# A change to a kernel

A Trainium2 kernel in raw Bass. Each change is traced through the code before it is run; then its result is given, and at the end why.

## The inputs

From the reference program:

~~~python
kernel_name = 'mk_adj_resnorm_d2_adj_r2_df4b3c'
_drawn_inputs = setup_inputs
def setup_inputs(seed: int=0):
    np.random.seed(seed)
    _w = jnp.asarray
    def _rec_inputs():
        import jax
        import jax.numpy as jnp
        _gk = jax.random.key(seed)
        x = -0.0002928 + 1 * jax.random.normal(jax.random.fold_in(_gk, 1), (4096, 256), jnp.float32)
        _a = jax.random.bernoulli(jax.random.fold_in(_gk, 2), 0.00195312, (4096, 4096))
        adj = _a.astype(jnp.int32)
        return (x, adj)
    x, adj = _rec_inputs()
    def _L0_gnn_setup():
        import jax, jax.numpy as jnp
        import numpy as np
        EPS = 1e-08
        key = jax.random.key(seed)
        k1, k2, k3 = jax.random.split(key, 3)
        N, IN_DIM, OUT_DIM = (4096, 256, 256)
        h = jax.random.normal(k1, (N, IN_DIM), dtype=jnp.float32)
        adj = jax.random.randint(k2, (N, N), 0, 2, dtype=jnp.int32)
        W = jax.random.normal(k3, (OUT_DIM, IN_DIM), dtype=jnp.float32) * (1.0 / np.sqrt(IN_DIM))
        return {'h': h, 'adj': adj, 'W': W}
    _L0_gnn_all = _L0_gnn_setup()
    _L0_gnn_in = {k: v for k, v in _L0_gnn_all.items() if k in ('W',)}
    del _L0_gnn_all
    def _L1_gnn_setup():
        import jax, jax.numpy as jnp
        import numpy as np
        N, D_IN, D_OUT = (4096, 256, 256)
        key = jax.random.key(seed)
        ks = jax.random.split(key, 8)
        scale_in = 1.0 / np.sqrt(D_IN)
        scale_cat = 1.0 / np.sqrt(2 * D_OUT)
        return {'x': jax.random.normal(ks[0], (N, D_IN), dtype=jnp.float32), 'adj': jax.random.randint(ks[1], (N, N), 0, 2, dtype=jnp.int32), 'W_self': jax.random.uniform(ks[2], (D_IN, D_OUT), jnp.float32, -scale_in, scale_in), 'b_self': jax.random.uniform(ks[3], (D_OUT,), jnp.float32, -scale_in, scale_in), 'W_nb': jax.random.uniform(ks[4], (D_IN, D_OUT), jnp.float32, -scale_in, scale_in), 'b_nb': jax.random.uniform(ks[5], (D_OUT,), jnp.float32, -scale_in, scale_in), 'W_comb': jax.random.uniform(ks[6], (2 * D_OUT, D_OUT), jnp.float32, -scale_cat, scale_cat), 'b_comb': jax.random.uniform(ks[7], (D_OUT,), jnp.float32, -scale_cat, scale_cat)}
    _L1_gnn_all = _L1_gnn_setup()
    _L1_gnn_in = {k: v for k, v in _L1_gnn_all.items() if k in ('W_self', 'b_self', 'W_nb', 'b_nb', 'W_comb', 'b_comb')}
    del _L1_gnn_all
    return {'x': x, 'adj': adj, 'L0_gnn_W': _L0_gnn_in['W'], 'L1_gnn_W_self': _L1_gnn_in['W_self'], 'L1_gnn_b_self': _L1_gnn_in['b_self'], 'L1_gnn_W_nb': _L1_gnn_in['W_nb'], 'L1_gnn_b_nb': _L1_gnn_in['b_nb'], 'L1_gnn_W_comb': _L1_gnn_in['W_comb'], 'L1_gnn_b_comb': _L1_gnn_in['b_comb']}
def setup_inputs(seed=0):
    import zlib
    import numpy as np
    out = dict(_drawn_inputs(seed))
    spreads = {}
    factors = {'L1_gnn_b_self': 6.224, 'L1_gnn_b_nb': 5.27, 'L1_gnn_b_comb': 3.169}
    for name, (base, spread) in spreads.items():
        noise = np.random.default_rng([zlib.crc32(name.encode()), seed]).standard_normal(out[name].shape)
        drawn = base * np.exp(spread * noise) if base else spread * noise
        out[name] = jnp.asarray(drawn.astype(out[name].dtype))
    for name, factor in factors.items():
        out[name] = (out[name] * factor).astype(out[name].dtype)
    return out
~~~

## The kernel

This version passes the check below. Parts that the changes do not touch are left out, as marked.

~~~python
import concourse.bass as bass
from concourse import mybir
from contextlib import ExitStack
import math
N, D, P = 4096, 256, 128
KD = D // P
NT = N // P
SUB = 4
SW = SUB * P
NS = N // SW
BITS = 8
NC = NT // BITS
UNITS = BITS // 2
UPS = NC * UNITS
QUARTER = N // 4
VW = 2 * D + 2
LOW = D + 2
# ... lines 18 to 21 left out
X1_SCALE = 2048.0
MASK_ONE = 2.0
EXP_BIAS = -1.0 + 13.0 * math.log(2.0)
def gnn_kernel(nc, x, adj, w0, w_self, b_self, w_nb, b_nb, w_comb, b_comb, out):
# ... lines 26 to 28 left out
    ds = bass.ds
    ctx = ExitStack()
    with ctx:
# ... lines 32 to 35 left out
        X = sb("X", [P, NT, D], f32)
        similar = sb("similar", [P, 2, KD, N], f16)
        values = sb("values", [P, NT, VW], f16)
# ... lines 39 to 48 left out
        M1 = sb("M1", [P, KD, D], f32)
        M2 = sb("M2", [P, KD, D], f32)
        bias = sb("bias", [P, D], f32)
        ident32 = sb("ident32", [P, P], f32)
# ... lines 53 to 56 left out
        bcol = sb("bcol", [P, 2 * KD], f32)
        norm2 = sb("norm2", [P, NT], f32)
        rnorm = sb("rnorm", [P, SUB], f32)
        mixed = sb("mixed", [P, SUB, D], f32)
# ... lines 61 to 71 left out
        stage = sb("stage", [P, SUB, D], f32)
        Wh = words[:, :, :, :].rearrange("p s c w -> p (s c w)").bitcast(f32).rearrange(
            "p (t d) -> p t d", d=D)
# ... lines 75 to 81 stand in the diff
        bcomb_in = wst[:, 6, :]
        bcast = wstT[:, 6:8, :].rearrange("p a (b n) -> p (a b) n", n=P)
        mask_flat = mask[:, :, :].rearrange("p b w -> p (b w)")
        xT = mask_flat[:, 0:4 * SW].bitcast(f32).rearrange("p (t k n) -> p t k n", t=SUB, k=KD)
        unit = mask_flat[:, 4 * SW:8 * SW].bitcast(f16).rearrange("p (h t d) -> p h t d", h=2, t=SUB)
# ... lines 87 to 92 stand in the diff
        feat = late[:, 2048:3072].rearrange("p (t d) -> p t d", d=D)
        result = late[:, 3072:4096].rearrange("p (t d) -> p t d", d=D)
# ... lines 95 to 101 stand in the diff
        consts, staged, ln_done = sem("consts"), sem("staged"), sem("layernorm_done")
        pool_step = sem("pool_step")
        w_t, w_tc = sem("w_transposed"), sem("w_copied")
        bc_done, fused, fused_copied = sem("bias_columns"), sem("weights_fused"), sem("fused_copied")
        xt_done, xt_copied = sem("x_transposed"), sem("x_copied")
        wh_done, wh_copied, sq_done = sem("wh_done"), sem("wh_copied"), sem("squares_done")
        n2_done, rn_done = sem("norm2_done"), sem("rnorm_done")
        unit_hi, unit_done = sem("unit_high"), sem("unit_done")
        ut_done, ut_copied = sem("unit_transposed"), sem("unit_copied")
# ... lines 111 to 120 left out
        sims, exps, highs, lows, masked, attended = (
            sem("sims"), sem("exps"), sem("highs"), sem("lows"), sem("masked"), sem("attended"))
# ... lines 123 to 126 left out
        x1_hi, x1_split = sem("x1_high"), sem("x1_split")
# ... lines 128 to 134 left out
        def since(eng, s, v):
            if not (isinstance(v, int) and v <= 0):
                eng.wait_ge(s, v)
        def pair_of(k):
            return UNITS - 1 - k % UNITS
# ... lines 140 to 143 left out
        def units_computed(s):
            return sum(1 for k in range(UNITS) if computed(s, k))
        def computed_before(s, c, k):
            return NC * sum(units_computed(i) for i in range(s)) + units_computed(s) * c + k
        def unit_at(s, c, k):
            return UPS * s + UNITS * c + k
        def quarter(tile, r):
            return 4 * tile + r + 1
        @block.sync
# ... lines 153 to 158 stand in the diff
                             adj[ds(tile * P, P), r * QUARTER:(r + 1) * QUARTER]).then_inc(adj_ready[r % 2], 16)
# ... lines 160 to 170 stand in the diff
                    since(sp, sims, unit_at(s, c, k) - 1)
                    sp.wait_ge(kept_done[s], 16 * NC * s)
                    sp.dma_start(mirror_in[:, k % 2, kk, :, :, :],
                                 kept[b, ds(c, 1), s, :, :, :, :].rearrange("o p t h n -> (o p) t h n")).then_inc(
                                     mirror_ready[b], 16)
            def keep_exps(s, c, k):
                for kk in computed(s, k):
                    b = 2 * pair_of(k) + kk
                    if b > s:
                        sp.wait_ge(lows, computed_before(s, c, k) + 1)
                        sp.dma_start(kept[s, :, b, :, ds(c, 1), :, :].rearrange("t p o h n -> p t (o h n)"),
                                     exps_split[:, k % 2, kk, :, :, :].rearrange("p t h n -> p t (h n)")).then_inc(
                                         kept_done[b], 16)
            def traffic(s, c):
                end = isinstance(c, int) and c == NC - 1
                for k in range(UNITS):
                    if k + 2 < UNITS:
# ... lines 188 to 192 left out
                    if s + 1 < NS and not (s + 2 == NS and end and k >= 2):
                        next_adj(SUB * (s + 1) + c, k)
# ... lines 195 to 199 left out
            def stage_x1(s):
                sp.dma_start(stage[:, :, :], X[:, ds(s * SUB, SUB), :]).then_inc(staged, 16)
            def store(s):
                sp.wait_ge(ln_done, NS + s + 1)
                sp.dma_start(out[ds(s * SW, SW), :].rearrange("(t p) d -> p t d", p=P),
                             result).then_inc(stored, 16)
            sp.wait_ge(ln_done, NS)
            stage_x1(0)
            with sp.Fori(1, NS) as s:
                sp.wait_ge(x1t_done, s)
# ... lines 210 to 212 left out
            sp.wait_ge(stored, 16 * NS)
        @block.gpsimd
        def _(pool):
# ... lines 216 to 221 left out
            for t, one in ((ident32, 1.0), (ident16, 1.0), (identb, 1.0), (diag2, MASK_ONE)):
                last = nc.gpsimd.affine_select(out=t[:], in_=t[:], compare_op=ALU.not_equal, fill=one, base=0,
                                               pattern=[[-1, P]], channel_multiplier=1)
            last.then_inc(consts, 1)
            with pool.Fori(0, NS) as g:
# ... lines 227 to 234 left out
            with pool.Fori(0, 2 * NS) as at:
                pool.wait_ge(var_done, at + 1)
# ... lines 237 to 239 left out
        def _(pe):
            pe.wait_ge(consts, 1)
            pe.wait_ge(w_in, 16 * 3)
            for i, w in enumerate((w0_in, wself_in, wnb_in)):
                for ko in range(KD):
                    for ki in range(KD):
# ... lines 246 to 263 stand in the diff
                for t in range(SUB):
                    for k in range(KD):
                        at = (t * KD + k) * P
                        last = nc.tensor.transpose(ps_flat[:, at:at + P],
                                                   stage[:, t, k * P:(k + 1) * P], ident32[:])
                last.then_inc(xt_done, 1)
            def project(g):
                pe.wait_ge(xt_copied, g + 1)
                since(pe, wh_copied, g)
                for t in range(SUB):
                    for k in range(KD):
                        last = nc.tensor.matmul(ps_flat[:, 1024 + t * D:1024 + (t + 1) * D], xT[:, t, k, :],
                                                w0T[:, k, :], start=(k == 0), stop=(k == KD - 1))
                last.then_inc(wh_done, 1)
            def transpose_unit(g):
                pe.wait_ge(unit_done, g + 1)
                since(pe, ut_copied, g)
                dst = ps_flat[:, 3072:4096].bitcast(f16)
                for h in range(2):
                    for k in range(KD):
                        for t in range(SUB):
                            at = (h * KD + k) * SW + t * P
# ... lines 286 to 292 stand in the diff
            with pe.Fori(1, NS - 1) as g:
                transpose_x(g + 1)
                project(g)
# ... lines 296 to 301 stand in the diff
                since(pe, masked, n - 1)
                for kk in mirrored(s, k):
                    b = 2 * pair_of(k) + kk
                    pe.wait_ge(mirror_ready[b], 16 * (NC * (s - b - 1) + c + 1))
                    dst = sim_ps[k % 2][:, kk * SW:(kk + 1) * SW].bitcast(f16)
                    for h in range(2):
                        for t in range(SUB):
                            at = h * SW + t * P
                            last = nc.tensor.transpose(dst[:, at:at + P], mirror_in[:, k % 2, kk, t, h, :], ident16[:])
                for kk in computed(s, k):
                    jb = NC * (2 * pair_of(k) + kk) + c
                    terms = [(hj, hi, d) for hj, hi in ((0, 0), (0, 1), (1, 0)) for d in range(KD)]
                    for i, (hj, hi, d) in enumerate(terms):
                        last = nc.tensor.matmul(sim_ps[k % 2][:, kk * SW:(kk + 1) * SW],
                                                similar[:, hj, d, ds(jb * P, P)],
                                                similar[:, hi, d, s * SW:(s + 1) * SW],
                                                start=(i == 0), stop=(i == len(terms) - 1))
                last.then_inc(sims, 1)
            def attend(s, c, k):
                n = unit_at(s, c, k)
                first = isinstance(c, int) and c == 0 and k == 0
                end = isinstance(c, int) and c == NC - 1 and k == UNITS - 1
                pe.wait_ge(masked, n + 1)
                if first:
                    since(pe, attn_read, s)
                for kk in range(2):
                    jb = NC * (2 * pair_of(k) + kk) + c
                    row = values[:, ds(jb, 1), :].rearrange("p o w -> p (o w)")
                    for t in range(SUB):
                        hi = Ph[:, k, kk, t * P:(t + 1) * P]
                        lo = Pl[:, k, kk, t * P:(t + 1) * P]
                        nc.tensor.matmul(out_ps[:, t, 0:D + 1], hi, row[:, 0:D + 1],
                                         start=first and kk == 0, stop=False, skip_group_check=True)
                        nc.tensor.matmul(out_ps[:, t, 0:D], hi, row[:, LOW:LOW + D],
                                         start=False, stop=False, skip_group_check=True)
                        last = nc.tensor.matmul(out_ps[:, t, 0:D + 1], lo, row[:, 0:D + 1],
                                                start=False, stop=end and kk == 1, skip_group_check=True)
# ... lines 339 to 361 stand in the diff
                    attend(s, 0, q - 2)
                with pe.Fori(1, NC) as c:
                    for q in range(UNITS):
                        similarities(s, c, q)
                        attend(s, c - 1 if q < 2 else c, (q - 2) % UNITS)
            for s in range(NS):
# ... lines 368 to 378 stand in the diff
                            at = (LOW if h else 0) + k * P
                            last = nc.tensor.matmul(ps[:, k, :],
                                                    x1s[:, ds(jb, 1), at:at + P].rearrange("p o n -> p (o n)"),
                                                    mask16[:, b, :],
                                                    start=first and b == 0 and h == 0,
                                                    stop=end and b == BITS - 1 and h == 1, skip_group_check=True)
                    last.then_inc(mask_used, 1)
            def transpose_x1(s):
                since(pe, x1t_copied, s)
                pe.wait_ge(staged, 16 * (NS + s + 1))
                for t in range(SUB):
                    for k in range(KD):
                        at = 1024 + (t * KD + k) * P
                        last = nc.tensor.transpose(
                            ps_flat[:, at:at + P],
                            stage[:, t, k * P:(k + 1) * P], ident32[:])
                last.then_inc(x1t_done, 1)
            def features(s):
                pe.wait_ge(x1t_copied, s + 1)
                pe.wait_ge(agg_copied, 2 * s + 2)
                since(pe, feat_sum, s)
                for t in range(SUB):
                    for k in range(KD):
                        nc.tensor.matmul(ps[:, 4 + t, 0:D], x1T[:, t, k, :], M1[:, k, :],
                                         start=(k == 0), stop=(k == KD - 1))
                    for k in range(KD):
                        last = nc.tensor.matmul(ps[:, 4 + t, D:2 * D], aggT[:, k, t * P:(t + 1) * P], M2[:, k, :],
                                                start=(k == 0), stop=(k == KD - 1))
                last.then_inc(feat_done, 1)
# ... lines 408 to 423 stand in the diff
                layer_tile(s, False)
            features(NS - 1)
        @block.scalar
        def _(act):
# ... lines 428 to 431 left out
            act.dma_start(wcomb_in, rows(w_comb)).then_inc(wc_in, 16)
            for i, b in enumerate((b_self, b_nb)):
                for k in range(KD):
                    act.dma_start(bcol[:, KD * i + k:KD * i + k + 1],
                                  b[k * P:(k + 1) * P].rearrange("(p o) -> p o", o=1)).then_inc(wc_in, 16)
# ... lines 437 to 445 stand in the diff
                nc.scalar.copy(wh, ps_flat[:, 1024:2048].rearrange("p (t d) -> p t d", d=D)).then_inc(wh_copied, 1)
                act.wait_ge(wh_copied, g + 1)
                for t in range(SUB):
                    last = nc.scalar.activation(sign_junk[:, t * D:(t + 1) * D],
                                                Wh[:, ds(g * SUB + t, 1), :].rearrange("p o d -> p (o d)"),
                                                ACT.Square, accum_out=norm2[:, ds(g * SUB + t, 1)])
                last.then_inc(sq_done, 1)
            def keep_unit(g):
                act.wait_ge(ut_done, g + 1)
                nc.scalar.copy(similar[:, :, :, ds(g * SW, SW)].rearrange("p h k n -> p (h k) n"),
                               ps_flat[:, 3072:4096].bitcast(f16).rearrange("p (a n) -> p a n", a=2 * KD)).then_inc(
                                   ut_copied, 1)
            def count_degree(tile, r, squared=None):
                act.wait_ge(bits_done, quarter(tile, r))
                act.wait_ge(sq_done, NS if squared is None else squared)
                since(act, deg_done, quarter(tile, r) - 1)
# ... lines 462 to 492 stand in the diff
                nc.scalar.activation(values[:, ds(g * SUB, SUB), 0:D], Wh[:, ds(g * SUB, SUB), :], ACT.Copy,
                                     scale=big[:, 2:3]).then_inc(vh_done, 1)
            def unit_exps(s, c, k):
# ... lines 496 to 499 left out
                z = sim_ps[k % 2][:, kks[0] * SW:2 * SW]
                act.wait_ge(sims, unit_at(s, c, k) + 1)
                nc.scalar.activation(z, z, ACT.Exp, bias=exp_bias[:], scale=1.0 / SIM_SCALE ** 2).then_inc(exps, 1)
                act.wait_ge(exps, f + 1)
                since(act, masked, unit_at(s, c, k) - 1)
                for sp_, cp in (((s, c),) if k >= 2 else ((s, c - 1),)):
                    if isinstance(cp, int) and cp < 0:
                        sp_, cp = s - 1, NC - 1
                    if sp_ >= 0:
                        for kk in computed(sp_, k + 2):
                            b = 2 * pair_of(k + 2) + kk
                            if b > sp_:
                                act.wait_ge(kept_done[b], 16 * (NC * sp_ + cp + 1))
                nc.scalar.copy(exps_split[:, k % 2, kks[0]:2, :, 0, :].rearrange("p k t n -> p (k t) n"),
                               z.rearrange("p (t n) -> p t n", n=P)).then_inc(highs, 1)
            def iteration(s, c):
                for k in range(UNITS):
                    unit_exps(s, c, k)
                    if s + 1 < NS:
                        count_degree(SUB * (s + 1) + c, k)
            for s in range(NS):
                act.wait_ge(words_t, s + 1)
                if s == 0:
                    act.wait_ge(vl_done, NS)
                nc.scalar.copy(words[:, s, :, :].rearrange("p c w -> p (c w)"), word_ps).then_inc(words_stored, 1)
# ... lines 525 to 530 stand in the diff
                nc.scalar.mul(aggT[:, 0, :], ps[:, 0, :], 1.0 / (MASK_ONE * X1_SCALE)).then_inc(agg_copied, 1)
                act.wait_ge(x1t_done, s + 1)
                nc.scalar.copy(x1T, ps_flat[:, 1024:2048].rearrange("p (t k n) -> p t k n", t=SUB, k=KD)).then_inc(
                    x1t_copied, 1)
# ... lines 535 to 549 stand in the diff
                since(dve, wh_done, g)
                nc.vector.tensor_copy(xT, ps_flat[:, 0:1024].rearrange("p (t k n) -> p t k n", t=SUB, k=KD)).then_inc(
                    xt_copied, 1)
            def guard_norms(g):
                dve.wait_ge(sq_done, g + 1)
                since(dve, unit_done, g)
                nc.vector.tensor_scalar(rnorm[:], norm2[:, ds(g * SUB, SUB)], EPS_SIM, 1.0 / SIM_SCALE ** 2,
                                        ALU.add, ALU.mult).then_inc(n2_done, 1)
            def split_units(g):
                dve.wait_ge(rn_done, g + 1)
                since(dve, ut_done, g)
                for t in range(SUB):
                    row = Wh[:, ds(g * SUB + t, 1), :].rearrange("p o d -> p (o d)")
                    last = nc.vector.tensor_scalar(unit[:, 0, t, :], row, rnorm[:, t:t + 1], None, ALU.mult)
                last.then_inc(unit_hi, 1)
                dve.wait_ge(unit_hi, g + 1)
                for t in range(SUB):
                    row = Wh[:, ds(g * SUB + t, 1), :].rearrange("p o d -> p (o d)")
                    last = nc.vector.scalar_tensor_tensor(unit[:, 1, t, :], row, rnorm[:, t:t + 1],
                                                          unit[:, 0, t, :], ALU.mult, ALU.subtract)
                last.then_inc(unit_done, 1)
            def pack(tile, r):
                m = quarter(tile, r)
                dve.wait_ge(adj_ready[r % 2], 16 * (2 * tile + r // 2) + 16)
                since(dve, deg_done, m - 2)
                since(dve, pairs_done, m - 2)
                for i in range(2):
                    last = nc.vector.tensor_scalar(bits[:, r % 2, i * SW:(i + 1) * SW],
                                                   adj_in[:, r % 2, i * SW:(i + 1) * SW],
                                                   0, float(2 ** (2 * r + i)), ALU.is_gt, ALU.mult)
                last.then_inc(bits_done, 1)
                dve.wait_ge(bits_done, m)
                since(dve, sums_done, 3 * tile + r - 1)
                nc.vector.tensor_tensor(out=pair[:, r % 2, :], in0=bits[:, r % 2, 0:SW],
                                        in1=bits[:, r % 2, SW:2 * SW], op=ALU.add).then_inc(pairs_done, 1)
                dve.wait_ge(pairs_done, m)
            def add_pair(s, t, r):
                tile = SUB * s + t
                if r == 0:
                    return
                if r == 1:
                    since(dve, words_t, s)
                row = row_words[:, ds(t, 1), :].rearrange("p o w -> p (o w)")
                if r > 1:
                    dve.wait_ge(sums_done, 3 * tile + r - 1)
# ... lines 595 to 600 stand in the diff
                split_units(g)
            def group_and_words(g):
                copy_xt(g + 1)
                for r in range(4):
                    pack(g - (NS - SUB - 1), r)
                    add_pair(0, g - (NS - SUB - 1), r)
                    if r == 1:
                        guard_norms(g)
                split_units(g)
            group_and_words(NS - SUB - 1)
            with dve.Fori(NS - SUB, NS - 1) as g:
# ... lines 612 to 617 stand in the diff
            nc.vector.tensor_scalar(big[:, 0:1], big[:, 0:1], EPS_SIM, None, ALU.add).then_inc(max_done, 1)
            dve.wait_ge(scale_done, 1)
            nc.vector.tensor_scalar(big[:, 2:3], big[:, 2:3], VAL_TOP, None, ALU.mult)
            nc.vector.tensor_scalar(big[:, 3:4], big[:, 3:4], 1.0 / VAL_TOP, None, ALU.mult).then_inc(vscale_done, 1)
            dve.wait_ge(vscale_done, 1)
            with dve.Fori(0, NS) as g:
                dve.wait_ge(vh_done, g + 1)
                nc.vector.scalar_tensor_tensor(values[:, ds(g * SUB, SUB), LOW:LOW + D], Wh[:, ds(g * SUB, SUB), :],
                                               big[:, 2:3], values[:, ds(g * SUB, SUB), 0:D],
                                               ALU.mult, ALU.subtract).then_inc(vl_done, 1)
            def unpack(s, c):
                since(dve, masked, UPS * s + UNITS * c)
                w = words[:, s, ds(c, 1), :].rearrange("p a w -> p (a w)")
                for b in range(BITS):
# ... lines 632 to 634 left out
                dve.wait_ge(unpacked, NC * s + c + 1)
                own = mask16[:, s, ds(c * P, P)]
                nc.vector.tensor_tensor(out=own, in0=own, in1=diag2[:], op=ALU.max).then_inc(diag_done, 1)
                dve.wait_ge(diag_done, NC * s + c + 1)
            def unit_low(s, c, k):
# ... lines 640 to 645 left out
                nc.vector.tensor_tensor(out=split[:, :, 1, :], in0=z, in1=split[:, :, 0, :],
                                        op=ALU.subtract).then_inc(lows, 1)
            def unit_mask(s, c, k):
# ... lines 649 to 667 left out
                last.then_inc(masked, 1)
            def read_attention(s):
                dve.wait_ge(attended, UPS * (s + 1))
                since(dve, attn_read, s)
                since(dve, ln_done, s)
                nc.vector.reciprocal(rsum[:], out_ps[:, :, D]).then_inc(rs_done, 1)
                dve.wait_ge(rs_done, s + 1)
                nc.vector.tensor_scalar(rsum[:], rsum[:], big[:, 3:4], None, ALU.mult).then_inc(rs_scaled, 1)
                dve.wait_ge(rs_scaled, s + 1)
                for t in range(SUB):
                    row = X[:, ds(SUB * s + t, 1), :].rearrange("p o d -> p (o d)")
                    last = nc.vector.scalar_tensor_tensor(mixed[:, t, :], out_ps[:, t, 0:D], rsum[:, t:t + 1], row,
                                                          ALU.mult, ALU.add)
                last.then_inc(attn_read, 1)
            def moments_of(tiles, at):
# ... lines 683 to 686 left out
                dve.wait_ge(st_done, at + 1)
                even, odd = stats[:, :, 0:3], stats[:, :, 3:6]
                nc.vector.tensor_tensor(out=mean_sum[:], in0=even[:, :, 1], in1=odd[:, :, 1], op=ALU.add)
                nc.vector.tensor_tensor(out=mean_gap[:], in0=even[:, :, 1], in1=odd[:, :, 1], op=ALU.subtract)
                nc.vector.tensor_tensor(out=squares[:], in0=even[:, :, 2], in1=odd[:, :, 2],
                                        op=ALU.add).then_inc(parts_done, 1)
                dve.wait_ge(parts_done, 2 * at + 1)
                nc.vector.tensor_scalar(mean[:], mean_sum[:], 0.5, None, ALU.mult)
                nc.vector.tensor_tensor(out=gap2[:], in0=mean_gap[:], in1=mean_gap[:], op=ALU.mult)
                nc.vector.tensor_scalar(squares[:], squares[:], 1.0 / D, EPS_LN, ALU.mult, ALU.add).then_inc(
                    parts_done, 1)
                dve.wait_ge(parts_done, 2 * at + 2)
                nc.vector.scalar_tensor_tensor(rstd[:], gap2[:], 0.25, squares[:], ALU.mult, ALU.add).then_inc(
                    var_done, 1)
            def normalise(dst, tiles, at):
                dve.wait_ge(rstd_done, at + 1)
                for t in range(SUB):
                    last = nc.vector.tensor_scalar(dst(t), tiles(t), mean[:, t:t + 1], rstd[:, t:t + 1],
                                                   ALU.subtract, ALU.mult)
                last.then_inc(ln_done, 1)
            def x_tile(s):
                return lambda t: X[:, ds(SUB * s + t, 1), :].rearrange("p o d -> p (o d)")
            def mixed_tile(t):
                return mixed[:, t, :]
            def iteration(s, c, finish):
# ... lines 712 to 724 stand in the diff
                    if finish and k == 3:
                        normalise(x_tile(s - 1), mixed_tile, s - 1)
            for s in range(NS):
                dve.wait_ge(words_stored, s + 1)
                iteration(s, 0, s > 0)
                with dve.Fori(1, NC) as c:
                    iteration(s, c, False)
            def unpack_late(s, c, begin):
                w = words[:, ds(s, 1), ds(c, 1), :].rearrange("p o a w -> p (o a w)")
                for b in range(BITS):
                    if not begin:
                        dve.wait_ge(mask_used, BITS * (NC * s + c - 1) + b + 1)
                    nc.vector.tensor_scalar(mask[:, b, :], w, 14 - b, 0x4000,
                                            ALU.logical_shift_left, ALU.bitwise_and).then_inc(mask_ready, 1)
            dve.wait_ge(deg_done, 4 * NT)
            nc.vector.tensor_reduce(out=rdeg[:], in_=degree[:], op=ALU.add, axis=AX.X).then_inc(deg_sum, 1)
            dve.wait_ge(deg_sum, 1)
            nc.vector.tensor_scalar(rdeg[:], rdeg[:], 1.0, None, ALU.max).then_inc(deg_max, 1)
            dve.wait_ge(deg_max, 1)
# ... lines 744 to 761 stand in the diff
                nc.vector.tensor_scalar(aggT[:, 1, :], ps[:, 1, :], 1.0 / (MASK_ONE * X1_SCALE), None,
                                        ALU.mult).then_inc(agg_copied, 1)
            def finish_features(s):
                dve.wait_ge(feat_done, s + 1)
                since(dve, ln_done, NS + s)
                nc.vector.tensor_tensor(out=feat, in0=ps[:, 4:8, 0:D],
                                        in1=bias[:].rearrange("p (o d) -> p o d", o=1).broadcast_to([P, SUB, D]),
                                        op=ALU.add).then_inc(feat_b, 1)
                dve.wait_ge(feat_b, s + 1)
                for t in range(SUB):
                    last = nc.vector.scalar_tensor_tensor(feat[:, t, :], ps[:, 4 + t, D:2 * D],
                                                          rdeg[:, ds(SUB * s + t, 1)], feat[:, t, :],
                                                          ALU.mult, ALU.add)
                last.then_inc(feat_sum, 1)
                dve.wait_ge(feat_sum, s + 1)
                nc.vector.scalar_tensor_tensor(feat, feat, 0.0, X[:, ds(SUB * s, SUB), :],
                                               ALU.max, ALU.add).then_inc(feat_res, 1)
                dve.wait_ge(feat_res, s + 1)
                moments_of(lambda t: feat[:, t, :], NS + s)
                since(dve, stored, 16 * s)
                normalise(lambda t: result[:, t, :], lambda t: feat[:, t, :], NS + s)
# ... lines 783 to 792 stand in the diff
                layer_tile(s, False)
            finish_features(NS - 1)
_INS = ['x', 'adj', 'L0_gnn_W', 'L1_gnn_W_self', 'L1_gnn_b_self', 'L1_gnn_W_nb', 'L1_gnn_b_nb',
# ... lines 796 to 811 left out
~~~

## The check

Each version is built for the chip and then run in the instruction-level simulator with its race detector on. The run must end, and the outputs must be finite and agree with the reference within bounds. A version can fail by a data race, a semaphore race, a deadlock, NaN or inf, wrong values, a read of memory that it has not written, or a refusal by the build. The simulator fills memory that was never written with NaN and refuses most reads of bytes that still belong to an earlier tile.

## Change 1, to the kernel above

~~~diff
--- before.py
+++ after.py
@@ -75,7 +75,7 @@
         wst = Ph[:, :, :, :].rearrange("p q k w -> p (q k w)").bitcast(f32).rearrange(
             "p (a d) -> p a d", d=D)
         w0_in, wself_in, wnb_in, wcomb_in = (
-            wst[:, 0:2, :], wst[:, 2:4, :], wst[:, 4:6, :], values[:, 0:4, 0:2 * D].bitcast(f32))
+            wst[:, 0:2, :], wst[:, 2:4, :], wst[:, 4:6, :], mixed[:, :, :])
         wstT = Pl[:, :, :, :].rearrange("p q k w -> p (q k w)").bitcast(f32).rearrange(
             "p (a d) -> p a d", d=D)
         w0T, wselfT, wnbT = wstT[:, 0:2, :], wstT[:, 2:4, :], wstT[:, 4:6, :]
@@ -87,6 +87,8 @@
         mask16 = mask_flat.bitcast(f16).rearrange("p (b w) -> p b w", w=SW)
         mask_pairs = mask_flat.bitcast(f16).rearrange("p (q w) -> p q w", w=2 * SW)
         x1s = values
+        Xc = X[:, :, :].rearrange("p (b c) d -> p c b d", c=NC)
+        x1c = x1s[:, :, :].rearrange("p (b c) d -> p c b d", c=NC)
         late = similar[:, :, :, :].rearrange("p h k n -> p (h k n)").bitcast(f32)
         aggT = late[:, 0:1024].rearrange("p (k n) -> p k n", k=KD)
         x1T = late[:, 1024:2048].rearrange("p (t k n) -> p t k n", t=SUB, k=KD)
@@ -95,7 +97,7 @@
         ps = ctx.enter_context(nc.psum_tensor("ps", [P, 8, 512], f32))
         ps_flat = ps[:, :, :].rearrange("p b w -> p (b w)")
         sim_ps = [ps_flat[:, 0:1024], ps_flat[:, 1024:2048]]
-        word_ps = sim_ps[0].bitcast(bf16)
+        word_ps = sim_ps[1].bitcast(bf16)
         out_ps = ps[:, 4:8, :]
         kept = nc.dram_tensor("kept_exps", (NS, NC, NS, P, SUB, 2, P), f16, kind="Internal").ap()
         x_first, x_rest, w_in, wc_in = sem("x_first"), sem("x_rest"), sem("w_in"), sem("wc_in")
@@ -153,6 +155,7 @@
         def _(sp):
             xv = x.rearrange("(t p) d -> p t d", p=P)
             sp.dma_start(X[:, 0:SUB, :], xv[:, 0:SUB, :]).then_inc(x_first, 16)
+            sp.dma_start(stage[:, :, :], xv[:, 0:SUB, :]).then_inc(staged, 16)
             sp.dma_start(X[:, SUB:NT, :], xv[:, SUB:NT, :]).then_inc(x_rest, 16)
             def load_adj(tile, r):
                 sp.dma_start(adj_in[:, r % 2, :],
@@ -160,11 +163,20 @@
             def next_adj(tile, r):
                 sp.wait_ge(bits_done, quarter(tile, r))
                 load_adj(tile if r < 2 else tile + 1, (r + 2) % 4)
+            def stage_x(g):
+                since(sp, xt_done, g)
+                sp.dma_start(stage[:, :, :], X[:, ds(g * SUB, SUB), :]).then_inc(staged, 16)
             load_adj(0, 0)
             load_adj(0, 1)
-            with sp.Fori(0, SUB) as t:
+            sp.wait_ge(x_rest, 16)
+            with sp.Fori(1, NS - SUB + 1) as g:
+                stage_x(g)
+            with sp.Fori(0, SUB - 1) as t:
+                stage_x(t + (NS - SUB + 1))
                 for r in range(4):
                     next_adj(t, r)
+            for r in range(4):
+                next_adj(SUB - 1, r)
             def load_mirror(s, c, k):
                 for kk in mirrored(s, k):
                     b = 2 * pair_of(k) + kk
@@ -246,18 +258,6 @@
                         last = nc.tensor.transpose(ps[:, i, ki * D + ko * P:ki * D + (ko + 1) * P],
                                                    w[:, ko, ki * P:(ki + 1) * P], ident32[:])
             last.then_inc(w_t, 1)
-            pe.wait_ge(w_tc, 1)
-            pe.wait_ge(wc_in, 16 * 6)
-            pe.wait_ge(bc_done, 1)
-            for i, wT in enumerate((wselfT, wnbT)):
-                for kd in range(KD):
-                    for km in range(KD):
-                        nc.tensor.matmul(ps[:, 3 + i, kd * D:(kd + 1) * D], wT[:, km, kd * P:(kd + 1) * P],
-                                         wcomb_in[:, KD * i + km, :], start=(km == 0), stop=(km == KD - 1))
-            for k in range(2 * KD):
-                last = nc.tensor.matmul(ps[:, 5, 0:D], bcast[:, k, :], wcomb_in[:, k, :],
-                                        start=(k == 0), stop=(k == 2 * KD - 1))
-            last.then_inc(fused, 1)
             def transpose_x(g):
                 since(pe, xt_copied, g)
                 pe.wait_ge(staged, 16 * g + 16)
@@ -286,7 +286,7 @@
                             last = nc.tensor.transpose(dst[:, at:at + P], unit[:, h, t, k * P:(k + 1) * P],
                                                        ident16[:])
                 last.then_inc(ut_done, 1)
-            pe.wait_ge(fused_copied, 2)
+            pe.wait_ge(w_tc, 2)
             transpose_x(0)
             transpose_x(1)
             project(0)
@@ -296,6 +296,19 @@
                 transpose_unit(g - 1)
             project(NS - 1)
             transpose_unit(NS - 2)
+            pe.wait_ge(wh_copied, NS)
+            pe.wait_ge(w_tc, 1)
+            pe.wait_ge(wc_in, 16 * 6)
+            pe.wait_ge(bc_done, 1)
+            for i, wT in enumerate((wselfT, wnbT)):
+                for kd in range(KD):
+                    for km in range(KD):
+                        nc.tensor.matmul(ps[:, 4 + i, kd * D:(kd + 1) * D], wT[:, km, kd * P:(kd + 1) * P],
+                                         wcomb_in[:, KD * i + km, :], start=(km == 0), stop=(km == KD - 1))
+            for k in range(2 * KD):
+                last = nc.tensor.matmul(ps[:, 3, 0:D], bcast[:, k, :], wcomb_in[:, k, :],
+                                        start=(k == 0), stop=(k == 2 * KD - 1))
+            last.then_inc(fused, 1)
             transpose_unit(NS - 1)
             def similarities(s, c, k):
                 n = unit_at(s, c, k)
@@ -339,23 +352,25 @@
                 last.then_inc(attended, 1)
             def transpose_words(s):
                 pe.wait_ge(sums_done, 3 * SUB * (s + 1))
-                since(pe, masked, UPS * s - 1)
+                since(pe, masked, UPS * s)
                 for t in range(SUB):
                     for c in range(NC):
                         last = nc.tensor.transpose(word_ps[:, c * SW + t * P:c * SW + (t + 1) * P],
                                                    row_words[:, t, c * P:(c + 1) * P], identb[:])
                 last.then_inc(words_t, 1)
             def attention_tile(s, begin):
+                if begin:
+                    pe.wait_ge(ut_copied, NS)
+                else:
+                    attend(s - 1, NC - 1, UNITS - 2)
+                similarities(s, 0, 0)
                 transpose_words(s)
                 if begin:
-                    pe.wait_ge(ut_copied, NS)
+                    pe.wait_ge(fused_copied, 2)
                     pe.wait_ge(vl_done, NS)
                 else:
-                    attend(s - 1, NC - 1, UNITS - 2)
+                    attend(s - 1, NC - 1, UNITS - 1)
                 pe.wait_ge(words_stored, s + 1)
-                similarities(s, 0, 0)
-                if not begin:
-                    attend(s - 1, NC - 1, UNITS - 1)
                 similarities(s, 0, 1)
                 for q in range(2, UNITS):
                     similarities(s, 0, q)
@@ -368,11 +383,15 @@
                 attention_tile(s, s == 0)
             for k in (UNITS - 2, UNITS - 1):
                 attend(NS - 1, NC - 1, k)
-            def aggregate(s, c):
+            def aggregate(s, c, begin):
                 first = isinstance(c, int) and c == 0
                 end = isinstance(c, int) and c == NC - 1
+                if begin:
+                    pe.wait_ge(x1_split, 1 if first else c + 2)
                 for b in range(BITS):
                     pe.wait_ge(mask_ready, BITS * (NC * s + c) + b + 1)
+                    if begin and first and b == BITS - 1:
+                        pe.wait_ge(x1_split, 2)
                     for k in range(KD):
                         for h in range(2):
                             jb = NC * b + c
@@ -408,16 +427,12 @@
             def layer_tile(s, begin):
                 if not begin:
                     pe.wait_ge(agg_copied, 2 * s)
-                else:
-                    pe.wait_ge(x1_split, 1)
-                aggregate(s, 0)
+                aggregate(s, 0, begin)
                 if not begin:
                     features(s - 1)
-                else:
-                    pe.wait_ge(x1_split, NC)
                 with pe.Fori(1, NC - 1) as c:
-                    aggregate(s, c)
-                aggregate(s, NC - 1)
+                    aggregate(s, c, begin)
+                aggregate(s, NC - 1, begin)
                 transpose_x1(s)
             layer_tile(0, True)
             with pe.Fori(1, NS) as s:
@@ -437,9 +452,6 @@
             act.dma_start(bcomb_in, b_comb.rearrange("(o d) -> o d", o=1).broadcast_to([P, D])).then_inc(wc_in, 16)
             act.wait_ge(w_t, 1)
             nc.scalar.copy(wstT[:, 2:6, :], ps[:, 1:3, :].rearrange("p i (k d) -> p (i k) d", k=KD)).then_inc(w_tc, 1)
-            act.wait_ge(fused, 1)
-            nc.scalar.copy(M1[:, :, :], ps[:, 3, :].rearrange("p (k d) -> p k d", k=KD))
-            nc.scalar.copy(M2[:, :, :], ps[:, 4, :].rearrange("p (k d) -> p k d", k=KD)).then_inc(fused_copied, 1)
             def keep_wh(g):
                 act.wait_ge(wh_done, g + 1)
                 wh = Wh[:, ds(g * SUB, SUB), :]
@@ -462,31 +474,20 @@
                 nc.scalar.activation(sign_junk[:], bits[:, r % 2, :], ACT.Sign,
                                      accum_out=degree[:, ds(tile, 1), r:r + 1].rearrange("p o h -> p (o h)")
                                      ).then_inc(deg_done, 1)
-            def stage_x(g):
-                since(act, xt_done, g)
-                act.dma_start(stage[:, :, :], X[:, ds(g * SUB, SUB), :]).then_inc(staged, 16)
-            act.wait_ge(x_first, 16)
-            stage_x(0)
-            act.wait_ge(x_rest, 16)
-            stage_x(1)
-            stage_x(2)
             keep_wh(0)
             with act.Fori(1, NS - SUB - 1) as g:
-                stage_x(g + 2)
                 keep_wh(g)
                 keep_unit(g - 1)
-            with act.Fori(NS - SUB - 1, NS - 2) as g:
-                stage_x(g + 2)
+            with act.Fori(NS - SUB - 1, NS - 1) as g:
                 keep_wh(g)
                 keep_unit(g - 1)
                 for r in range(4):
                     count_degree(g - (NS - SUB - 1), r, g + 1)
-            keep_wh(NS - 2)
-            keep_unit(NS - 3)
-            for r in range(4):
-                count_degree(SUB - 1, r, NS - 1)
             keep_wh(NS - 1)
             keep_unit(NS - 2)
+            act.wait_ge(fused, 1)
+            nc.scalar.copy(M1[:, :, :], ps[:, 4, :].rearrange("p (k d) -> p k d", k=KD))
+            nc.scalar.copy(M2[:, :, :], ps[:, 5, :].rearrange("p (k d) -> p k d", k=KD)).then_inc(fused_copied, 1)
             keep_unit(NS - 1)
             act.wait_ge(vscale_done, 1)
             with act.Fori(0, NS) as g:
@@ -525,6 +526,15 @@
                 iteration(s, 0)
                 with act.Fori(1, NC) as c:
                     iteration(s, c)
+            def high_x1(c, b0, b1):
+                nc.scalar.mul(x1c[:, c, b0:b1, 0:D], Xc[:, c, b0:b1, :], X1_SCALE).then_inc(x1_hi, 1)
+            act.wait_ge(attended, UPS * NS)
+            act.wait_ge(ln_done, NS - 1)
+            high_x1(0, 0, BITS - 1)
+            act.wait_ge(ln_done, NS)
+            high_x1(0, BITS - 1, BITS)
+            for c in range(1, NC):
+                high_x1(c, 0, BITS)
             with act.Fori(0, NS) as s:
                 act.wait_ge(mask_used, BITS * NC * (s + 1))
                 since(act, feat_done, s)
@@ -535,15 +545,7 @@
         @block.vector
         def _(dve):
             dve.wait_ge(w_t, 1)
-            nc.vector.tensor_copy(w0T, ps[:, 0, :].rearrange("p (k d) -> p k d", k=KD))
-            dve.wait_ge(wc_in, 16 * 6)
-            dve.wait_ge(consts, 1)
-            for k in range(2 * KD):
-                last = nc.vector.tensor_scalar(bcast[:, k, :], ident32[:], 0.0, bcol[:, k:k + 1], ALU.mult, ALU.add)
-            last.then_inc(bc_done, 1)
-            dve.wait_ge(fused, 1)
-            nc.vector.tensor_tensor(out=bias[:], in0=ps[:, 5, 0:D], in1=bcomb_in, op=ALU.add).then_inc(
-                fused_copied, 1)
+            nc.vector.tensor_copy(w0T, ps[:, 0, :].rearrange("p (k d) -> p k d", k=KD)).then_inc(w_tc, 1)
             nc.vector.memset(values[:, :, D:D + 2], 1.0)
             def copy_xt(g):
                 dve.wait_ge(xt_done, g + 1)
@@ -595,6 +597,11 @@
                 nc.vector.tensor_tensor(out=row, in0=pair[:, 0, :] if r == 1 else row, in1=pair[:, r % 2, :],
                                         op=ALU.add).then_inc(sums_done, 1)
             copy_xt(0)
+            dve.wait_ge(wc_in, 16 * 6)
+            dve.wait_ge(consts, 1)
+            for k in range(2 * KD):
+                last = nc.vector.tensor_scalar(bcast[:, k, :], ident32[:], 0.0, bcol[:, k:k + 1], ALU.mult, ALU.add)
+            last.then_inc(bc_done, 1)
             with dve.Fori(0, NS - SUB - 1) as g:
                 copy_xt(g + 1)
                 guard_norms(g)
@@ -612,6 +619,9 @@
                 group_and_words(g)
             guard_norms(NS - 1)
             split_units(NS - 1)
+            dve.wait_ge(fused, 1)
+            nc.vector.tensor_tensor(out=bias[:], in0=ps[:, 3, 0:D], in1=bcomb_in, op=ALU.add).then_inc(
+                fused_copied, 1)
             dve.wait_ge(sq_done, NS)
             nc.vector.tensor_reduce(out=big[:, 0:1], in_=norm2[:], op=ALU.max, axis=AX.X).then_inc(top_done, 1)
             dve.wait_ge(top_done, 1)
@@ -712,13 +722,12 @@
                 unpack(s, c)
                 for k in range(UNITS):
                     unit_low(s, c, k)
+                    if finish and k == 0:
+                        read_attention(s - 1)
                     if s + 1 < NS:
                         pack(SUB * (s + 1) + c, k)
+                        add_pair(s + 1, c, k)
                     unit_mask(s, c, k)
-                    if s + 1 < NS:
-                        add_pair(s + 1, c, k)
-                    if finish and k == 0:
-                        read_attention(s - 1)
                     if finish and k == 1:
                         dve.wait_ge(attn_read, s)
                         moments_of(mixed_tile, s - 1)
@@ -744,18 +753,19 @@
             nc.vector.reciprocal(rdeg[:], rdeg[:]).then_inc(rdeg_done, 1)
             dve.wait_ge(masked, UPS * NS)
             unpack_late(0, 0, True)
+            def low_x1(c, b0, b1, at):
+                dve.wait_ge(x1_hi, at)
+                nc.vector.scalar_tensor_tensor(x1c[:, c, b0:b1, LOW:LOW + D], Xc[:, c, b0:b1, :], X1_SCALE,
+                                               x1c[:, c, b0:b1, 0:D], ALU.mult, ALU.subtract).then_inc(x1_split, 1)
             read_attention(NS - 1)
+            low_x1(0, 0, BITS - 1, 1)
             dve.wait_ge(attn_read, NS)
             moments_of(mixed_tile, NS - 1)
             normalise(x_tile(NS - 1), mixed_tile, NS - 1)
             dve.wait_ge(ln_done, NS)
-            Xc = X[:, :, :].rearrange("p (b c) d -> p c b d", c=NC)
-            x1c = x1s[:, :, :].rearrange("p (b c) d -> p c b d", c=NC)
-            for c in range(NC):
-                nc.vector.tensor_scalar(x1c[:, c, :, 0:D], Xc[:, c, :, :], X1_SCALE, None, ALU.mult).then_inc(x1_hi, 1)
-                dve.wait_ge(x1_hi, c + 1)
-                nc.vector.scalar_tensor_tensor(x1c[:, c, :, LOW:LOW + D], Xc[:, c, :, :], X1_SCALE,
-                                               x1c[:, c, :, 0:D], ALU.mult, ALU.subtract).then_inc(x1_split, 1)
+            low_x1(0, BITS - 1, BITS, 2)
+            for c in range(1, NC):
+                low_x1(c, 0, BITS, 2 + c)
             def keep_aggregate(s):
                 dve.wait_ge(mask_used, BITS * NC * (s + 1))
                 since(dve, feat_done, s)
@@ -783,10 +793,11 @@
             def layer_tile(s, begin):
                 if not begin:
                     unpack_late(s, 0, False)
-                with dve.Fori(1, NC) as c:
-                    unpack_late(s, c, False)
+                unpack_late(s, 1, False)
                 if not begin:
                     finish_features(s - 1)
+                with dve.Fori(2, NC) as c:
+                    unpack_late(s, c, False)
                 keep_aggregate(s)
             layer_tile(0, True)
             with dve.Fori(1, NS) as s:
~~~

### Trace

1. Hunks in order.
   - `wcomb_in` moves from `values` to `mixed`.
   - `Xc`, `x1c` are hoisted.
   - `word_ps` moves from `sim_ps[0]` (banks 0, 1) to `sim_ps[1]` (banks 2, 3).
   - SP stages x itself; tile group 0 comes straight from DRAM. ACT's `stage_x` goes, with its waits on `x_first` and `x_rest`.
   - PE's weight fusion moves behind the projections. M1 and M2 sums go to banks 4 and 5, the bias sum to bank 3. The early wait becomes `w_tc` 2.
   - `attention_tile` is reordered, and `transpose_words` waits on `masked` `UPS * s`.
   - `aggregate` waits on `x1_split` itself; the high halves of x1 move to ACT.
   - ACT's fused copies move late; so does DVE's bias add. `w0T` now signals `w_tc`.
   - DVE moves `read_attention` and `add_pair`. `layer_tile` peels c=1.

2. `wcomb_in`: `mixed` is [128, 4, 256] fp32, the shape of the four row groups. Its first other writer is `read_attention(0)`, behind `attended`. PE's reads of it precede `attended` in program order, and `fused` covers their completion. No clash.

3. Staging counts, NS=8. Stage 0 is issued at once. The first loop stages g=1..4, the second 5, 6, 7, each waiting `xt_done >= g`. Since `transpose_x(g-1)` itself waited for `staged` 16g, one staging DMA is in flight at a time, so the shared semaphore is unambiguous. Total 128; `stage_x1(0)` brings 144 = 16*(NS+1). Consistent.

4. Does SP's interleaving deadlock? After `stage_x(5)` (xt_done 5, PE trip g=3), SP waits for bits 1..4. Those come from DVE's `group_and_words(3)`, which first needs `copy_xt(4)`, whose x is already staged. `pack(0, 2)` needs the reload issued after bits 1. The next trip needs x 5, staged before these waits. The last staging, x 7, needs xt_done 7 and precedes `next_adj(2, r)`; DVE's g=6 needs it. ACT's merged loop g=3..6 counts tiles 0..3 as before. It progresses.

5. Who waits for the load of `X[:, 0:SUB, :]`? The only printed wait on `x_first` was ACT's, and it is removed. SP waits on `x_rest` only. Stage 0 reads DRAM, not X. `read_attention(0)` reads X tiles 0..3 on DVE. The Trainium skill's DMA page says completion on an issuing queue is not FIFO. Among the printed lines nothing waits on `x_first` itself; an omitted line could hold a wait. This stays open as a likely unordered pair.

6. Early PSUM: w transposes fill banks 0, 1, 2. ACT copies banks 1, 2, DVE bank 0, each raising `w_tc`; PE waits for 2 before `transpose_x(0)`. The later `wait_ge(w_tc, 1)` comes after both increments are known. Closed by `pe.wait_ge(w_tc, 2)`.

7. Fusion banks: bank 3 was the upper half of the wh region 1024:2048. `pe.wait_ge(wh_copied, NS)` waits for ACT's last read. Banks 4 and 5 have no earlier user in the printed lines; unit transposes use 6 and 7. `bcast` is made after `copy_xt(0)` and `bc_done` is waited for. ACT waits `fused` after `keep_unit(NS - 2)`, which needs only `transpose_unit(6)`, ahead of the fusion on PE. No cycle.

8. Who protects bank 3 until DVE reads the bias? DVE after `split_units(7)` does `dve.wait_ge(fused, 1)` and reads `ps[:, 3, 0:D]`, then raises `fused_copied`. PE after the fusion runs:
   - `transpose_unit(7)`, waiting `unit_done` 8, raised by DVE before the bias add;
   - `pe.wait_ge(ut_copied, NS)`, raised by ACT's `keep_unit(7)`, behind ACT's M1 and M2 copies but not behind DVE's add;
   - `similarities(0, 0, 0)`, into banks 0 and 1, with `since(masked, -1)` empty;
   - `transpose_words(0)`, waiting `sums_done` 12, raised by DVE in `group_and_words(6)`, before the bias add, and `since(pe, masked, 0)`, which emits nothing;
   - only then `pe.wait_ge(fused_copied, 2)`.

9. Does `transpose_words(0)` touch those bytes? `word_ps` is flat fp32 1024:2048 seen as bf16. With c=2, t=0, the column is bf16 1024, which is fp32 column 1024+512 = 1536, exactly the start of bank 3. c=2 covers 1536..1791, which are the 256 columns of `ps[:, 3, 0:D]`. So the PE transpose overwrites the very bias sum that DVE reads, with no edge from DVE's read to PE's write. Before the change a wait on `fused_copied` 2 stood ahead of everything.

10. How probable is the bad timing? Twelve 512-column matmuls stand between, so DVE would usually finish first, and values may be right. Order by timing is still no order: the semaphores give none, and the PSUM page also names a shared bank × quadrant between PE and DVE as a collision.

11. M1 and M2 in banks 4 and 5: ACT's copies precede `keep_unit(7)`, and the first `attend` comes after `fused_copied` 2. Ordered. `bcomb_in` and `bcast` in Ph and Pl are overwritten only by later DVE work.

12. Later tiles: for s>=1, `transpose_words` waits `masked` 16s, so unit 3 of the last step has left banks 2, 3. ACT copies words before `iteration(s, 0)`. `read_attention(s-1)` before `unit_mask(s, 0, 0)` waits `attended` 16s, which PE reaches through `attend(s-1, 3, 3)`, needing only `masked` 16s. No cycle.

13. x1 split: ACT raises `x1_hi` to 1 (b 0..6), 2 (b 7), then 3, 4, 5; DVE waits 1, 2, 2+c. PE waits 1, then 2 at b=7, then c+2 = 3, 4, 5. Blocks b=7 are tiles 28..31, covered by `ln_done` NS. ACT writes `values` after `attended` 128. Matches.

14. `layer_tile`: DVE's c=1 unpack waits `mask_used` of c=0, which PE raises before `features(s-1)`; `finish_features` then waits `feat_done`. Progresses.

15. Weighing: the bank 3 overwrite against DVE's bias read is unordered on printed lines, and it is met first, at the start of attention. The unawaited `x_first` load is a second, later pair. Neither blocks nor produces NaN by itself. The forecast is a reported data race.

Verdict before the run: it fails with a data race (chance of passing: 6 in 100).

### Result

The version failed with a data race.

~~~text
PsumBankConflict: PSUM bank conflict (core 0): PE WRITE(ps) and the earlier DVE READ(ps) both use PSUM bank 3, partitions 0-31, and nothing orders them: the earlier instruction is DVE instruction #147 and engine PE is only synchronized with DVE instructions through #146.
Prior Instruction I-8526 : DVE TensorTensor wait:S[weights_fused]>=1 out=[dt.float32@bias_set:[[256, 128], [1, 256]]] in=[dt.float32@ps_set+1536:[[4096, 128], [1, 256]], dt.float32@Ph_set+1536:[[2048, 128], [1, 256]]] op=AluOpType.add  update:S[fused_copied]++1
Current Instruction I-1455 :  PE Matmult out=[dt.bfloat16@ps_set+3072:[[8192, 128], [1, 128]]] in=[dt.bfloat16@identb_set:[[128, 128], [1, 128]], dt.bfloat16@row_words_set+256:[[2048, 128], [1, 128]]] start_tensor_calc=True stop_tensor_calc=True is_transpose=True tile_size=(128, 128) tile_position=(0, 0) 
~~~

## Trying a fix

Steps 8 and 9 found this: DVE #147 (I-8526) reads the bias sum in bank 3, while PE's I-1455, writing at `ps_set+3072`, is `transpose_words(0)` with c=2, t=0. `fused_copied` must be awaited before it. Step 5's unawaited `x_first` load is mended too.

~~~diff
--- before.py
+++ after.py
@@ -169,4 +169,5 @@
             load_adj(0, 0)
             load_adj(0, 1)
+            sp.wait_ge(x_first, 16)
             sp.wait_ge(x_rest, 16)
             with sp.Fori(1, NS - SUB + 1) as g:
@@ -365,7 +366,8 @@
                     attend(s - 1, NC - 1, UNITS - 2)
                 similarities(s, 0, 0)
+                if begin:
+                    pe.wait_ge(fused_copied, 2)
                 transpose_words(s)
                 if begin:
-                    pe.wait_ge(fused_copied, 2)
                     pe.wait_ge(vl_done, NS)
                 else:
~~~

PE now passes `fused_copied` 2 before any word transpose, so DVE's bank 3 read is complete. Both increments need only `fused`, raised earlier on PE, so no cycle arises. SP's wait on `x_first` reaches DVE through `staged` and `xt_done`, ahead of `read_attention(0)`; a second wait in a left-out line would be harmless. The remaining risk is a fault in the reordered attention or x1 code that the first stop hid. Chance of passing: 86 in 100.

The patched version passed the check.

The run confirms that the patched version passes, though not on a chip. The moved `fused_copied` wait cures the bank 3 fault and gives up overlap of `transpose_words(0)` with DVE's bias add; ACT's M1 and M2 copies were already ordered before it through `ut_copied` NS. The two `fused_copied` increments do not "need only `fused`": `keep_unit(NS - 2)` and `split_units(NS - 1)` precede them, and neither waits on PE work behind the moved wait, so there is still no cycle. "Unawaited `x_first` load" was a guess at left-out lines; its added wait was not tested alone and may be more order than needed.

## Why change 1 failed

The deciding rule is the message's: PE and DVE may not use one PSUM bank and the same partitions unordered. The Trainium skill's page "PSUM — Partial Sum Buffer" says that two engines which access one bank and 32-partition quadrant at the same time raise a collision, and that the colliding reads mostly get wrong data, so a chip run could be harmed whenever the timings meet (not run). Before change 1, `pe.wait_ge(fused_copied, 2)` stood ahead of `transpose_x(0)` and of all PE work after it.

The trace in hindsight. The forecast of a data race was right. Step 8 decided it by listing PE's waits ahead of `transpose_words(0)`, and step 9 by placing c=2 at fp32 column 1536; the message bears out both.

Step 10's "Twelve 512-column matmuls" rests on the left-out definition of `computed`, and its timing remark is a guess. Step 11's claim about Ph and Pl rests partly on left-out lines of `unit_mask`.

Step 5 kept its doubt about `x_first` open. Step 15 went too far when it stated that doubt as a fact ("a second, later pair"). The failing run stopped at bank 3, and the patched version carries a wait of its own on `x_first`, so neither run shows such a race.

To carry over. When a PSUM result or another user of its bank is moved, or the wait for the result's reader is delayed, list every later write to that bank and its partitions, through bitcast views too, and check that each is ordered after every reader of the result.
